# A change to a kernel

A Trainium2 kernel in Tile for eight cores. Each change is traced through the code before it is run; then its result is given, and at the end why.

## The kernel

This version passes the check below.

~~~python
import math
import concourse.bass as bass
import concourse.tile as tile
from concourse import mybir
from concourse.masks import make_identity
AF = mybir.ActivationFunctionType
ALU = mybir.AluOpType
BF = mybir.dt.bfloat16
F32 = mybir.dt.float32
I16 = mybir.dt.int16
I32 = mybir.dt.int32
ET = mybir.EngineType
EPS = 1e-5
AXES = ("core_a", "core_b", "hbm")
def input_shard_spec():
    return {"adj": (AXES, None), "x": (AXES, None), "L0_gnn_beta": (AXES,)}
def kernel(tc, ins, outs):
    nc = tc.nc
    G = [list(range(8))]
    out = outs[0]
    E, D, H, T = 8, 128, 256, 4
    C_DE = math.sqrt(math.pi) / 2.0
    R2 = math.sqrt(2.0)
    YMIN = -15840
    TINY = 2.0 ** -100
    with (
        tc.tile_pool(name="big", bufs=1) as big,
        tc.tile_pool(name="wk", bufs=2) as wk,
        tc.tile_pool(name="sm", bufs=2) as sm,
        tc.tile_pool(name="ps", bufs=1, space=bass.MemoryType.PSUM) as ps,
        nc.allow_non_contiguous_dma(reason="small parameter loads"),
        tc.manual_schedule(engines={ET.Activation, ET.DVE, ET.PE, ET.Pool}),
    ):
        V, S, P, PE = nc.vector, nc.scalar, nc.gpsimd, nc.tensor
        adjT = big.tile([128, 8, 4, 512], BF, name="adjT")
        adjN = {}
        adjv = ins["adj"][:].rearrange("(a p) c -> p a c", p=128)
        x = ins["x"]
        xt = big.tile([128, 4, 128], BF, name="xt")
        xp = big.tile([128, 4, 128], BF, name="xp")
        def load_adj(eng, k):
            adjN[k] = wk.tile([128, 4, 512], BF, name="adjN", bufs=4)
            eng.dma_start(adjN[k][:], adjv[:, :, k * 512:(k + 1) * 512])
        nc.sync.dma_start(xt[:], x[:, :].rearrange("(t p) f -> p t f", p=128))
        load_adj(S, 0)
        S.preload_act_table_set("natural_log_exp_and_others")
        for k in range(1, 8):
            load_adj(nc.sync, k)
        P.dma_start(xp[:], x[:, :].rearrange("(p t) f -> p t f", t=4))
        Kb = big.tile([128, 128], BF, name="Kb")
        P.dma_start(Kb[:], ins["L0_gnn_kernel"][:, :])
        gbias = big.tile([128, 128], BF, name="gbias")
        P.dma_start(gbias[:], ins["L0_gnn_bias"][:].unsqueeze(0).to_broadcast([128, 128]))
        bown = big.tile([128, 4], BF, name="bown")
        P.dma_start(bown[:], ins["L0_gnn_beta"][:].rearrange("(t p) -> p t", p=128))
        gam = big.tile([128, 2], BF, name="gam")
        P.dma_start(gam[:, 0:1], ins["L0_ffn_gamma"][:].unsqueeze(1))
        P.dma_start(gam[:, 1:2], ins["L0_ffn_beta"][:].unsqueeze(1))
        cst = big.tile([128, 4], F32, name="cst")
        V.memset(cst[:, 2:3], math.e)
        V.memset(cst[:, 3:4], -R2)
        V.memset(cst[:, 0:1], EPS)
        V.memset(cst[:, 1:2], -0.5)
        ident = big.tile([128, 128], BF, name="ident")
        make_identity(nc, ident[:])
        M0 = big.tile([128, 128], BF, name="M0")
        P.affine_select(out=M0[:], in_=ident[:], pattern=[[0, 128]], compare_op=ALU.is_ge,
                        fill=-1.0, base=126, channel_multiplier=-1)
        P.memset(M0[:, 127:128], 0.0)
        e127 = big.tile([1, 128], BF, name="e127")
        P.memset(e127[:], 0.0)
        P.memset(e127[:, 127:128], 1.0)
        raw = {}
        Wmsg = big.tile([128, 128], BF, name="Wmsg")
        Bm = big.tile([128, 128], BF, name="Bm")
        def small_loads():
            for l, nm in ((0, "L0_ffn"), (1, "L1_ffn")):
                wr = big.tile([128, E], BF, name=f"wr_{l}")
                P.dma_start(wr[:], ins[nm + ("_Wr" if l == 0 else "_Wg")][:, :])
                b1 = big.tile([1, E * H], BF, name=f"b1_{l}")
                P.dma_start(b1[:], ins[nm + "_b1"][:].flatten().unsqueeze(0))
                br = big.tile([1, 2, E], BF, name=f"br_{l}")
                if l == 0:
                    P.dma_start(br[:, 0, :], ins[nm + "_br"][:].unsqueeze(0))
                else:
                    P.dma_start(br[:, 0, :], ins[nm + "_bg"][:].unsqueeze(0))
                    P.dma_start(br[:, 1, :], ins[nm + "_bias"][:].unsqueeze(0))
                b2 = big.tile([E, D], BF, name=f"b2_{l}")
                P.dma_start(b2[:], ins[nm + "_b2"][:, :])
                w1 = wk.tile([128, E, H], BF, name="w1", bufs=1)
                nc.sync.dma_start(w1[:], ins[nm + "_W1"][:].rearrange("e d h -> d e h"))
                w2 = big.tile([128, E, 2, D], BF, name=f"w2_{l}")
                nc.sync.dma_start(w2[:], ins[nm + "_W2"][:].rearrange("e (p k) d -> p e k d", k=2))
                raw[l] = (w1, wr, b1, br, w2, b2)
            nc.sync.dma_start(Wmsg[:], ins["L1_gnn_W"][:, :])
            nc.sync.dma_start(Bm[:], ins["L1_gnn_B"][:].unsqueeze(0).to_broadcast([128, 128]))
        misc = ps.tile([128, 512], F32, name="misc", tag="misc")
        pt_v = misc[:, 0:128].bitcast(BF).rearrange("p (t f) -> p t f", t=2)
        lg_v = misc[:, 128:144].rearrange("p (t f) -> p t f", t=2)
        fr_v = misc[:, 144:152]
        pb_v = misc[:, 256:512].rearrange("p (t f) -> p t f", t=2)
        POS = [0, 2, 3, 4, 5, 6, 1, 7]
        L = big.tile([128, 8, 4, 4, 128], BF, name="L")
        uP = [big.tile([128, 2, 4, 4, 128], F32, name=f"u{c}")[:] for c in range(2)]
        uP.append(adjT[:, 2:6].rearrange("p a b c -> p (a b c)").bitcast(F32)
                  .rearrange("p (u a t b) -> p u a t b", u=2, a=4, t=4))
        SRC = [POS[q // 4] * 4 + q % 4 for q in range(32)]
        def transp(k):
            tp = ps.tile([128, 4, 512], BF, name="tp", tag="h", bufs=2)
            for jt in range(4):
                for it in range(4):
                    PE.transpose(tp[:, jt, it * 128:(it + 1) * 128], adjN[k][:, it, jt * 128:(jt + 1) * 128], ident[:])
            V.tensor_scalar(adjT[:, k], tp[:], TINY, None, ALU.max)
        def w_ln(q):
            S.activation(L[:, q].rearrange("q j t p -> q j p t"),
                         adjT[:, POS[q]].rearrange("q j (p t) -> q j p t", t=4), AF.Ln)
            a = L[:, q].bitcast(I16)
            V.tensor_scalar(a, a, YMIN, None, ALU.min)
        def w_exp(q):
            S.activation(uP[q // 2][:, q % 2], L[:, q], AF.Exp, bias=0.0, scale=-1.0)
        def w_de(c, h):
            o = L[:, 2 * c:2 * c + 2, :, 2 * h:2 * h + 2, :].rearrange("q u j t p -> q (u j) t p")
            if c < 3:
                i = uP[c][:, :, :, 2 * h:2 * h + 2, :].rearrange("q u j t p -> q (u j) t p")
                S.activation(o, i, AF.Derivative_Erf, bias=cst[:, 3:4], scale=R2)
            else:
                S.activation(o, o, AF.Derivative_Erf, bias=0.0, scale=R2)
        def newton(q, t):
            r = adjT[:, POS[q]].rearrange("q j (p t) -> q t j p", t=4)[:, t]
            y0 = wk.tile([128, 4, 128], BF, name="n_y", bufs=2)
            a = wk.tile([128, 4, 128], F32, name="n_a", bufs=1)
            b = wk.tile([128, 4, 128], F32, name="n_b", bufs=1)
            o = L[:, q, :, t, :]
            P.tensor_scalar(y0[:].bitcast(I16), r.bitcast(I16), -1.0, 32498.0, ALU.mult, ALU.add)
            yield
            P.tensor_tensor(a[:], r, y0[:], ALU.mult)
            yield
            P.tensor_scalar(a[:], a[:], 1.0, -1.5, ALU.mult, ALU.add)
            yield
            P.tensor_tensor(b[:], a[:], a[:], ALU.mult)
            yield
            P.tensor_scalar(b[:], b[:], 1.0, 0.75, ALU.mult, ALU.add)
            yield
            P.tensor_tensor(a[:], b[:], y0[:], ALU.mult)
            yield
            P.tensor_scalar(o, a[:], -1.0, 1.0, ALU.mult, ALU.add)
            yield
        def newton_all(items):
            for q, t in items:
                yield from newton(q, t)
        def y_min(q, h):
            a = L[:, q, :, 2 * h:2 * h + 2, :].bitcast(I16)
            V.tensor_scalar(a, a, YMIN, None, ALU.min)
        nw = newton_all([(6, t) for t in range(4)] + [(7, t) for t in range(4)])
        def pool_steps(n):
            for _ in range(n):
                next(nw, None)
        xn = big.tile([128, 4, 128], BF, name="xn")
        st = sm.tile([128, 4, 6], F32, name="st")
        mv = sm.tile([128, 4, 2], F32, name="mv")
        rs0 = sm.tile([128, 4], F32, name="rs0")
        for t in range(4):
            V.bn_stats(st[:, t, :], xt[:, t, :])
        for t in range(4):
            V.bn_aggr(mv[:, t, :], st[:, t, :])
        S.activation(rs0[:], mv[:, :, 1], AF.Ln, bias=cst[:, 0:1], scale=1.0)
        S.activation(rs0[:], rs0[:], AF.Exp, bias=0.0, scale=-0.5)
        for t in range(4):
            V.tensor_scalar(xn[:, t, :], xt[:, t, :], mv[:, t, 0:1], rs0[:, t:t + 1], ALU.subtract, ALU.mult)
        V.memset(xn[:, :, 127:128], 1.0)
        xall = big.tile([128, 8, 4, 128], BF, name="xall")
        with tc.collective(replica_groups=G, shared_outs=[xall[:]], sems=1) as cc:
            n = cc.remote_dma_broadcast_einops(xall[:], xn[:], remote_sem=cc.sems[0], repeat="R p t f -> S p R t f")
            cc.wait_inc(cc.sems[0], n, acquire=[xall[:]])
        small_loads()
        transp(0)
        w_ln(0)
        transp(1)
        w_exp(0)
        Kf = big.tile([128, 129], BF, name="Kf")
        p = ps.tile([128, 128], F32, name="p_k", tag="y", bufs=2)
        PE.matmul(p[:], lhsT=M0[:], rhs=Kb[:], start=True, stop=True)
        V.tensor_copy(Kf[:, 0:128], p[:])
        V.tensor_copy(Kf[:, 128:129], ident[:, 127:128])
        dg = big.tile([128, 4, 128], BF, name="dg")
        for t in range(4):
            V.tensor_scalar(dg[:, t, :], ident[:], bown[:, t:t + 1], None, ALU.mult)
        xb = big.tile([128, 4, 128], F32, name="xb")
        P.tensor_tensor(xb[:], xp[:], gbias[:].unsqueeze(1).to_broadcast([128, 4, 128]), ALU.add)
        A0 = big.tile([128, 128], BF, name="A0")
        V.tensor_scalar(A0[:], M0[:], gam[:, 0:1], None, ALU.mult)
        V.tensor_copy(A0[:, 127:128], gam[:, 1:2])
        agg = ps.tile([128, 512], F32, name="agg", tag="acc")
        aggv = agg[:].rearrange("f (p t) -> f t p", t=4)
        def l0(k):
            for jt in range(4):
                j = 4 * k + jt
                PE.matmul(agg[:], lhsT=xall[:, k, jt, :], rhs=adjT[:, k, jt, :], start=(j == 0), stop=(j == 31),
                          skip_group_check=True)
        pool_steps(14)
        transp(2)
        w_ln(1)
        w_exp(1)
        transp(3)
        w_ln(2)
        w_exp(2)
        l0(0)
        for t in range(4):
            PE.matmul(agg[:, t * 128:(t + 1) * 128], lhsT=xn[:, t, :], rhs=dg[:, t, :], start=False, stop=False,
                      skip_group_check=True)
        transp(4)
        w_ln(3)
        w_exp(3)
        l0(1)
        transp(5)
        l0(2)
        transp(6)
        l0(3)
        transp(7)
        l0(4)
        l0(5)
        pool_steps(12)
        Wf, Wr2 = {}, {}
        def fold_r(l):
            w1, wr, b1, br, w2, b2 = raw[l]
            Wf[l] = big.tile([128, E, H], BF, name=f"W1f_{l}")
            Wr2[l] = big.tile([128, 2, E], BF, name=f"Wrf_{l}")
            A = A0 if l == 0 else M0
            p = fr_v
            PE.matmul(p, lhsT=A[:], rhs=wr[:], start=True, stop=False)
            if l == 1:
                PE.matmul(p, lhsT=e127[:], rhs=br[:, 1, :], start=False, stop=False)
            PE.matmul(p, lhsT=e127[:], rhs=br[:, 0, :], start=False, stop=True)
            V.tensor_copy(Wr2[l][:, 0, :], p)
            V.tensor_tensor(Wr2[l][:, 1, :], p, Wr2[l][:, 0, :], ALU.subtract)
        def fold_q(l, qs):
            w1, wr, b1, br, w2, b2 = raw[l]
            A = A0 if l == 0 else M0
            w1v = w1[:].rearrange("p e h -> p (e h)")
            W1v = Wf[l][:].rearrange("p e h -> p (e h)")
            for q in qs:
                p = ps.tile([128, 512], F32, name="p_fold", tag="y", bufs=2)
                PE.matmul(p[:], lhsT=A[:], rhs=w1v[:, q * 512:(q + 1) * 512], start=True, stop=False)
                PE.matmul(p[:], lhsT=e127[:], rhs=b1[:, q * 512:(q + 1) * 512], start=False, stop=True)
                V.tensor_copy(W1v[:, q * 512:(q + 1) * 512], p[:])
        fold_r(0)
        l0(6)
        fold_q(0, (0, 1))
        l0(7)
        aggs = big.tile([128, 4, 128], BF, name="aggs")
        V.tensor_copy(aggs[:], aggv)
        w_ln(4)
        w_exp(4)
        w_ln(5)
        w_exp(5)
        ko = ps.tile([128, 4, 256], F32, name="ko", tag="h", bufs=2)
        for t in range(4):
            PE.matmul(ko[:, t, 0:129], lhsT=aggs[:, t, :], rhs=Kf[:],
                      start=(t % 2 == 0), stop=(t % 2 == 1), skip_group_check=True)
        sc = big.tile([128, 4], F32, name="sc")
        V.reciprocal(sc[:], ko[:, :, 128])
        x1 = wk.tile([128, 4, 128], F32, name="x1", tag="xx", bufs=2)
        x2 = wk.tile([128, 4, 128], F32, name="x2", tag="xx", bufs=2)
        class LN:
            def __init__(self, lname, hf, double, ones_col):
                self.hf, self.double, self.n = hf, double, 127 if ones_col else 128
                self.s = sm.tile([128, 2, 6], F32, name="ln_s")
                self.mv = sm.tile([128, 2, 2], F32, name="ln_mv")
                self.rs = sm.tile([128, 2], F32, name="ln_rs")
                self.z = wk.tile([128, 2, 128], BF, name="z", bufs=4)
                if ones_col:
                    P.memset(self.z[:, :, 127:128], 1.0)
                self.lname = lname
            def stats(self, xin):
                self.x = xin
                for t in range(2):
                    V.bn_stats(self.s[:, t, :], xin[:, t, :])
                for t in range(2):
                    V.bn_aggr(self.mv[:, t, :], self.s[:, t, :])
                V.tensor_scalar(self.rs[:], self.mv[:, :, 1], (1.0 + EPS) if self.double else 1.0,
                                EPS * EPS if self.double else EPS, ALU.mult, ALU.add)
                P.tensor_tensor(self.rs[:], self.rs[:], cst[:, 1:2].to_broadcast([128, 2]), ALU.pow)
            def apply(self):
                n = self.n
                for t in range(2):
                    V.tensor_scalar(self.z[:, t, 0:n], self.x[:, t, 0:n], self.mv[:, t, 0:1], self.rs[:, t:t + 1],
                                    ALU.subtract, ALU.mult)
            def transpose(self, dst):
                p = pt_v
                for t in range(2):
                    PE.transpose(p[:, t, :], self.z[:, t, :], ident[:])
                V.tensor_copy(dst, p)
        class MoE:
            def __init__(self, l, hf, func):
                self.l, self.hf, self.func = l, hf, func
                self.zT = wk.tile([128, 2, 128], BF, name="zT", bufs=2)
                self.g = sm.tile([128, 2, 8], F32, name="g")
                self.acc = sm.tile([128, 2, 128], F32, name="macc")
                self.h, self.y = {}, {}
            def logits(self):
                self.lg = lg_v
                for t in range(2):
                    for k in range(2):
                        PE.matmul(self.lg[:, t, :], lhsT=self.zT[:, t, :], rhs=Wr2[self.l][:, k, :],
                                  start=(k == 0), stop=(k == 1), skip_group_check=True)
            def gate(self):
                def bc(a):
                    return a.unsqueeze(2).to_broadcast([128, 2, 8])
                srt = sm.tile([128, 2, 8], F32, name="srt")
                ls = sm.tile([128, 2, 8], F32, name="ls")
                th = sm.tile([128, 2], F32, name="th")
                wlo = sm.tile([128, 2], F32, name="wlo")
                g, g2 = self.g, sm.tile([128, 2, 8], F32, name="g2")
                self.gb = sm.tile([128, 2, 8], BF, name="gb")
                V.tensor_copy(ls[:], self.lg)
                for t in range(2):
                    V.max(srt[:, t, :], ls[:, t, :])
                V.tensor_tensor(g[:], ls[:], bc(srt[:, :, 0]), ALU.is_ge)
                V.tensor_tensor(g2[:], ls[:], bc(srt[:, :, 1]), ALU.is_ge)
                if self.l == 0:
                    V.tensor_tensor(th[:], srt[:, :, 0], srt[:, :, 1], ALU.subtract)
                    S.activation(th[:], th[:], AF.Tanh, bias=0.0, scale=0.5)
                    V.tensor_scalar(wlo[:], th[:], -0.5, 0.5, ALU.mult, ALU.add)
                else:
                    ex = sm.tile([128, 2], F32, name="ex")
                    V.tensor_tensor(ex[:], srt[:, :, 1], srt[:, :, 0], ALU.subtract)
                    P.tensor_tensor(ex[:], cst[:, 2:3].to_broadcast([128, 2]), ex[:], ALU.pow)
                    V.tensor_scalar(wlo[:], ex[:], 1.0, None, ALU.add)
                    V.reciprocal(wlo[:], wlo[:])
                    V.tensor_tensor(ex[:], ex[:], wlo[:], ALU.mult)
                    V.tensor_tensor(th[:], wlo[:], ex[:], ALU.subtract)
                    wlo = ex
                V.tensor_tensor(g[:], g[:], bc(th[:]), ALU.mult)
                V.tensor_tensor(g[:], g[:], bc(wlo[:]), ALU.add)
                V.tensor_tensor(g[:], g[:], g2[:], ALU.mult)
                V.tensor_copy(self.gb[:], g[:])
            def base_pe(self):
                gT = sm.tile([8, 2, 128], BF, name="gT")
                for t in range(2):
                    PE.transpose(pt_v[0:8][:, t, :], self.gb[:, t, :], ident[:])
                V.tensor_copy(gT[:], pt_v[0:8])
                for t in range(2):
                    PE.matmul(pb_v[:, t, :], lhsT=gT[:, t, :], rhs=raw[self.l][5][:], start=True, stop=True,
                              skip_group_check=True)
            def base_add(self):
                V.tensor_tensor(self.acc[:], pb_v, self.acc[:], ALU.add)
            def H(self, s):
                ph = self.h[s] = ps.tile([128, 2, 2, 256], F32, name="ph", tag="h", bufs=2)
                for e in range(2):
                    for k in range(2):
                        PE.matmul(ph[:, e, k, :], lhsT=Wf[self.l][:, 2 * s + e, k::2],
                                  rhs=self.zT[:].rearrange("f t p -> f (t p)"), start=True, stop=True,
                                  skip_group_check=True)
            def A(self, s):
                ph = self.h[s]
                self.h[s] = wk.tile([128, 2, 2, 256], BF, name="hT", bufs=3)
                S.activation(self.h[s][:], ph[:], self.func)
            def Y(self, s):
                py = self.y[s] = ps.tile([128, 2, 2, 128], F32, name="py", tag="y", bufs=2)
                for e in range(2):
                    for t in range(2):
                        for k in range(2):
                            PE.matmul(py[:, e, t, :], lhsT=self.h[s][:, e, k, t * 128:(t + 1) * 128],
                                      rhs=raw[self.l][4][:, 2 * s + e, k, :], start=(k == 0), stop=(k == 1),
                                      skip_group_check=True)
            def C(self, s, last=None):
                for e in range(2):
                    for t in range(2):
                        ee = 2 * s + e
                        o = last[:, t, :] if (ee == 7) else self.acc[:, t, :]
                        i = self.x[:, t, :] if (ee == 0) else self.acc[:, t, :]
                        V.scalar_tensor_tensor(o, self.y[s][:, e, t, :], self.g[:, t, ee:ee + 1], i,
                                               ALU.mult, ALU.add)
        ln = [LN("a", hf, True, True) for hf in range(2)]
        m = [MoE(0, hf, AF.Gelu) for hf in range(2)]
        for hf in range(2):
            for t in (2 * hf, 2 * hf + 1):
                V.scalar_tensor_tensor(x1[:, t, :], ko[:, t, 0:128], sc[:, t:t + 1], xb[:, t, :], ALU.mult, ALU.add)
            m[hf].x = x1[:, 2 * hf:2 * hf + 2, :]
            ln[hf].stats(m[hf].x)
            pool_steps(2)
        S.preload_act_table_set("gelu_and_others")
        ln[0].apply()
        ln[0].transpose(m[0].zT[:])
        m[0].logits()
        m[0].H(0)
        ln[1].apply()
        m[0].gate()
        m[0].A(0)
        m[0].H(1)
        ln[1].transpose(m[1].zT[:])
        m[0].A(1)
        fold_q(0, (2,))
        m[0].Y(0)
        m[0].H(2)
        m[0].C(0)
        fold_q(0, (3,))
        m[0].A(2)
        m[0].base_pe()
        m[0].Y(1)
        m[0].H(3)
        m[0].C(1)
        m[0].base_add()
        m[1].logits()
        m[0].A(3)
        m[0].Y(2)
        m[1].H(0)
        m[1].gate()
        m[0].C(2)
        m[1].A(0)
        m[0].Y(3)
        m[1].H(1)
        m[0].C(3, x2[:, 0:2, :])
        lnb = [LN("b", hf, False, False) for hf in range(2)]
        m[1].A(1)
        m[1].base_pe()
        m[1].Y(0)
        m[1].H(2)
        pool_steps(8)
        lnb[0].stats(x2[:, 0:2, :])
        m[1].C(0)
        lnb[0].apply()
        m[1].base_add()
        m[1].A(2)
        m[1].Y(1)
        m[1].H(3)
        m[1].C(1)
        z2T = big.tile([128, 4, 128], BF, name="z2T")
        z2v = z2T[:].rearrange("f a b -> f (a b)").rearrange("f (p t) -> f t p", t=4)
        lnb[0].transpose(z2v[:, 0:2, :])
        m[1].A(3)
        m[1].Y(2)
        m[1].C(2)
        m[1].Y(3)
        m[1].C(3, x2[:, 2:4, :])
        pool_steps(5)
        lnb[1].stats(x2[:, 2:4, :])
        Bc = big.tile([128, 128], F32, name="Bc")
        P.tensor_scalar(Bc[:], Bm[:], C_DE, 0.0, ALU.mult, ALU.add)
        lnb[1].apply()
        lnb[1].transpose(z2v[:, 2:4, :])
        for q in (6, 7):
            y_min(q, 0)
        pm = ps.tile([128, 4, 128], F32, name="pm", tag="y", bufs=2)
        for t in range(4):
            PE.matmul(pm[:, t, :], lhsT=z2T[:, t, :], rhs=Wmsg[:], start=True, stop=True, skip_group_check=True)
        msg = big.tile([128, 4, 128], BF, name="msg")
        V.scalar_tensor_tensor(msg[:], pm[:], C_DE, Bc[:].unsqueeze(1).to_broadcast([128, 4, 128]), ALU.mult, ALU.add)
        every = big.tile([128, 8, 4, 128], BF, name="every")
        with tc.collective(replica_groups=G, shared_outs=[every[:]], sems=1) as cc:
            n = cc.remote_dma_broadcast_einops(every[:], msg[:], remote_sem=cc.sems[0], repeat="R p t f -> S p R t f")
            cc.wait_inc(cc.sems[0], n, acquire=[every[:]])
        pool_steps(100)
        fold_r(1)
        fold_q(1, range(4))
        for q in (6, 7):
            y_min(q, 1)
        for c in range(4):
            w_de(c, 0)
        po = ps.tile([128, 4, 128], F32, name="po", tag="acc")
        def gnn(hf, cs):
            for q in [c * 8 + k for c in cs for k in range(8)]:
                for t in (2 * hf, 2 * hf + 1):
                    PE.matmul(po[:, t, :], lhsT=L[:, q // 4, q % 4, t, :],
                              rhs=every[:, SRC[q] // 4, SRC[q] % 4, :], start=(q == 0 and t == 2 * hf),
                              stop=(q == 31 and t == 2 * hf + 1), skip_group_check=True)
        x3 = wk.tile([128, 4, 128], F32, name="x3", tag="xx", bufs=2)
        ln = [LN("c", hf, False, True) for hf in range(2)]
        m = [MoE(1, hf, AF.Relu) for hf in range(2)]
        yo = [big.tile([128, 2, 128], BF, name=f"yo{h}") for h in range(2)]
        fin = [big.tile([128, 8, 2, 128], BF, name=f"fin{h}") for h in range(2)]
        def x3_ln(hf):
            r = slice(2 * hf, 2 * hf + 2)
            m[hf].x = x3[:, r, :]
            V.tensor_tensor(x3[:, r, :], po[:, r, :], x2[:, r, :], ALU.add)
            ln[hf].stats(x3[:, r, :])
            ln[hf].apply()
        gnn(0, range(4))
        x3_ln(0)
        w_de(0, 1)
        w_de(1, 1)
        gnn(1, (0,))
        ln[0].transpose(m[0].zT[:])
        m[0].logits()
        m[0].H(0)
        m[0].H(1)
        m[0].gate()
        w_de(2, 1)
        m[0].A(0)
        w_de(3, 1)
        m[0].A(1)
        gnn(1, (1, 2))
        m[0].Y(0)
        m[0].C(0)
        gnn(1, (3,))
        x3_ln(1)
        m[0].H(2)
        m[0].Y(1)
        m[0].base_pe()
        m[0].H(3)
        m[0].A(2)
        m[0].A(3)
        m[0].C(1)
        ln[1].transpose(m[1].zT[:])
        m[1].logits()
        m[1].H(0)
        m[0].Y(2)
        m[1].gate()
        m[0].base_add()
        m[0].C(2)
        m[0].Y(3)
        m[1].A(0)
        m[1].H(1)
        m[0].C(3, yo[0])
        m[1].A(1)
        m[1].Y(0)
        m[1].H(2)
        m[1].base_pe()
        m[1].C(0)
        m[1].base_add()
        m[1].A(2)
        m[1].Y(1)
        m[1].H(3)
        m[1].C(1)
        m[1].A(3)
        m[1].Y(2)
        m[1].C(2)
        m[1].Y(3)
        m[1].C(3, yo[1])
        with tc.collective(replica_groups=G, shared_outs=[f[:] for f in fin], sems=2) as cc:
            for h in range(2):
                n = cc.remote_dma_broadcast_einops(fin[h][:], yo[h][:], remote_sem=cc.sems[h],
                                                   repeat="R p t f -> S p R t f")
                cc.wait_inc(cc.sems[h], n, acquire=[fin[h][:]])
        ov = out[:].rearrange("(r p t) f -> p r t f", p=128, r=8)
        for h in range(2):
            (nc.sync, nc.scalar)[h].dma_start(ov[:, :, 2 * h:2 * h + 2, :], fin[h][:])
~~~

## The check

Each version is built for the chip and then run in the instruction-level simulator with its race detector on. The run must end, and the outputs must be finite and agree with the reference within bounds. A version can fail by a data race, a semaphore race, a deadlock, NaN or inf, wrong values, a read of memory that it has not written, or a refusal by the build. The simulator fills memory that was never written with NaN and refuses most reads of bytes that still belong to an earlier tile. Tile gives a tile its slot at its first write; tiles of one tag take their slots in the order in which the code first writes them, while other ready work may be reordered; a deadlock over slots is found when the kernel is built.

## Change 1, to the kernel above

~~~diff
--- before.py
+++ after.py
@@ -29,7 +29,7 @@
         tc.tile_pool(name="sm", bufs=2) as sm,
         tc.tile_pool(name="ps", bufs=1, space=bass.MemoryType.PSUM) as ps,
         nc.allow_non_contiguous_dma(reason="small parameter loads"),
-        tc.manual_schedule(engines={ET.Activation, ET.DVE, ET.PE, ET.Pool}),
+        tc.manual_schedule(engines={ET.Activation, ET.DVE, ET.PE, ET.Pool, ET.SP}),
     ):
         V, S, P, PE = nc.vector, nc.scalar, nc.gpsimd, nc.tensor
         adjT = big.tile([128, 8, 4, 512], BF, name="adjT")
@@ -47,6 +47,10 @@
         for k in range(1, 8):
             load_adj(nc.sync, k)
         P.dma_start(xp[:], x[:, :].rearrange("(p t) f -> p t f", t=4))
+        xn = big.tile([128, 4, 128], BF, name="xn")
+        xall = big.tile([128, 8, 4, 128], BF, name="xall")
+        xcc = tc.collective(replica_groups=G, shared_outs=[xall[:]], sems=1)
+        cc0 = xcc.__enter__()
         Kb = big.tile([128, 128], BF, name="Kb")
         P.dma_start(Kb[:], ins["L0_gnn_kernel"][:, :])
         gbias = big.tile([128, 128], BF, name="gbias")
@@ -76,17 +80,17 @@
         def small_loads():
             for l, nm in ((0, "L0_ffn"), (1, "L1_ffn")):
                 wr = big.tile([128, E], BF, name=f"wr_{l}")
-                P.dma_start(wr[:], ins[nm + ("_Wr" if l == 0 else "_Wg")][:, :])
+                nc.sync.dma_start(wr[:], ins[nm + ("_Wr" if l == 0 else "_Wg")][:, :])
                 b1 = big.tile([1, E * H], BF, name=f"b1_{l}")
-                P.dma_start(b1[:], ins[nm + "_b1"][:].flatten().unsqueeze(0))
+                nc.sync.dma_start(b1[:], ins[nm + "_b1"][:].flatten().unsqueeze(0))
                 br = big.tile([1, 2, E], BF, name=f"br_{l}")
                 if l == 0:
-                    P.dma_start(br[:, 0, :], ins[nm + "_br"][:].unsqueeze(0))
+                    nc.sync.dma_start(br[:, 0, :], ins[nm + "_br"][:].unsqueeze(0))
                 else:
-                    P.dma_start(br[:, 0, :], ins[nm + "_bg"][:].unsqueeze(0))
-                    P.dma_start(br[:, 1, :], ins[nm + "_bias"][:].unsqueeze(0))
+                    nc.sync.dma_start(br[:, 0, :], ins[nm + "_bg"][:].unsqueeze(0))
+                    nc.sync.dma_start(br[:, 1, :], ins[nm + "_bias"][:].unsqueeze(0))
                 b2 = big.tile([E, D], BF, name=f"b2_{l}")
-                P.dma_start(b2[:], ins[nm + "_b2"][:, :])
+                nc.sync.dma_start(b2[:], ins[nm + "_b2"][:, :])
                 w1 = wk.tile([128, E, H], BF, name="w1", bufs=1)
                 nc.sync.dma_start(w1[:], ins[nm + "_W1"][:].rearrange("e d h -> d e h"))
                 w2 = big.tile([128, E, 2, D], BF, name=f"w2_{l}")
@@ -99,11 +103,11 @@
         lg_v = misc[:, 128:144].rearrange("p (t f) -> p t f", t=2)
         fr_v = misc[:, 144:152]
         pb_v = misc[:, 256:512].rearrange("p (t f) -> p t f", t=2)
-        POS = [0, 2, 3, 4, 5, 6, 1, 7]
+        POS = [0, 1, 3, 4, 5, 6, 2, 7]
         L = big.tile([128, 8, 4, 4, 128], BF, name="L")
         uP = [big.tile([128, 2, 4, 4, 128], F32, name=f"u{c}")[:] for c in range(2)]
-        uP.append(adjT[:, 2:6].rearrange("p a b c -> p (a b c)").bitcast(F32)
-                  .rearrange("p (u a t b) -> p u a t b", u=2, a=4, t=4))
+        uP.append(adjT[:].rearrange("p a b c -> p (a b c)").bitcast(F32)[:, 0:6144]
+                  .rearrange("p (u a t b) -> p u a t b", u=2, a=6, t=4)[:, :, 0:4])
         SRC = [POS[q // 4] * 4 + q % 4 for q in range(32)]
         def transp(k):
             tp = ps.tile([128, 4, 512], BF, name="tp", tag="h", bufs=2)
@@ -114,14 +118,15 @@
         def w_ln(q):
             S.activation(L[:, q].rearrange("q j t p -> q j p t"),
                          adjT[:, POS[q]].rearrange("q j (p t) -> q j p t", t=4), AF.Ln)
+        def w_min(q):
             a = L[:, q].bitcast(I16)
             V.tensor_scalar(a, a, YMIN, None, ALU.min)
         def w_exp(q):
             S.activation(uP[q // 2][:, q % 2], L[:, q], AF.Exp, bias=0.0, scale=-1.0)
         def w_de(c, h):
-            o = L[:, 2 * c:2 * c + 2, :, 2 * h:2 * h + 2, :].rearrange("q u j t p -> q (u j) t p")
+            o = L[:, 2 * c:2 * c + 2, :, 2 * h:2 * h + 2, :].rearrange("q u j t p -> q u j (t p)")
             if c < 3:
-                i = uP[c][:, :, :, 2 * h:2 * h + 2, :].rearrange("q u j t p -> q (u j) t p")
+                i = uP[c][:, :, :, 2 * h:2 * h + 2, :].rearrange("q u j t p -> q u j (t p)")
                 S.activation(o, i, AF.Derivative_Erf, bias=cst[:, 3:4], scale=R2)
             else:
                 S.activation(o, o, AF.Derivative_Erf, bias=0.0, scale=R2)
@@ -145,17 +150,26 @@
             yield
             P.tensor_scalar(o, a[:], -1.0, 1.0, ALU.mult, ALU.add)
             yield
+        def newton_dve(q, t):
+            r = adjT[:, POS[q]].rearrange("q j (p t) -> q t j p", t=4)[:, t]
+            y0 = wk.tile([128, 4, 128], BF, name="n_y2", bufs=1)
+            a = wk.tile([128, 4, 128], F32, name="n_a2", bufs=1)
+            b = wk.tile([128, 4, 128], F32, name="n_b2", bufs=1)
+            V.tensor_scalar(y0[:].bitcast(I16), r.bitcast(I16), -1.0, 32498.0, ALU.mult, ALU.add)
+            V.tensor_tensor(a[:], r, y0[:], ALU.mult)
+            V.scalar_tensor_tensor(b[:], a[:], -3.0, a[:], ALU.add, ALU.mult)
+            V.scalar_tensor_tensor(a[:], b[:], 3.0, y0[:], ALU.add, ALU.mult)
+            V.tensor_scalar(L[:, q, :, t, :], a[:], -1.0, 1.0, ALU.mult, ALU.add)
         def newton_all(items):
             for q, t in items:
                 yield from newton(q, t)
         def y_min(q, h):
             a = L[:, q, :, 2 * h:2 * h + 2, :].bitcast(I16)
             V.tensor_scalar(a, a, YMIN, None, ALU.min)
-        nw = newton_all([(6, t) for t in range(4)] + [(7, t) for t in range(4)])
+        nw = newton_all([(6, t) for t in range(4)] + [(7, t) for t in range(2)])
         def pool_steps(n):
             for _ in range(n):
                 next(nw, None)
-        xn = big.tile([128, 4, 128], BF, name="xn")
         st = sm.tile([128, 4, 6], F32, name="st")
         mv = sm.tile([128, 4, 2], F32, name="mv")
         rs0 = sm.tile([128, 4], F32, name="rs0")
@@ -168,58 +182,10 @@
         for t in range(4):
             V.tensor_scalar(xn[:, t, :], xt[:, t, :], mv[:, t, 0:1], rs0[:, t:t + 1], ALU.subtract, ALU.mult)
         V.memset(xn[:, :, 127:128], 1.0)
-        xall = big.tile([128, 8, 4, 128], BF, name="xall")
-        with tc.collective(replica_groups=G, shared_outs=[xall[:]], sems=1) as cc:
-            n = cc.remote_dma_broadcast_einops(xall[:], xn[:], remote_sem=cc.sems[0], repeat="R p t f -> S p R t f")
-            cc.wait_inc(cc.sems[0], n, acquire=[xall[:]])
+        n = cc0.remote_dma_broadcast_einops(xall[:], xn[:], remote_sem=cc0.sems[0], repeat="R p t f -> S p R t f")
+        cc0.wait_inc(cc0.sems[0], n, acquire=[xall[:]])
+        xcc.__exit__(None, None, None)
         small_loads()
-        transp(0)
-        w_ln(0)
-        transp(1)
-        w_exp(0)
-        Kf = big.tile([128, 129], BF, name="Kf")
-        p = ps.tile([128, 128], F32, name="p_k", tag="y", bufs=2)
-        PE.matmul(p[:], lhsT=M0[:], rhs=Kb[:], start=True, stop=True)
-        V.tensor_copy(Kf[:, 0:128], p[:])
-        V.tensor_copy(Kf[:, 128:129], ident[:, 127:128])
-        dg = big.tile([128, 4, 128], BF, name="dg")
-        for t in range(4):
-            V.tensor_scalar(dg[:, t, :], ident[:], bown[:, t:t + 1], None, ALU.mult)
-        xb = big.tile([128, 4, 128], F32, name="xb")
-        P.tensor_tensor(xb[:], xp[:], gbias[:].unsqueeze(1).to_broadcast([128, 4, 128]), ALU.add)
-        A0 = big.tile([128, 128], BF, name="A0")
-        V.tensor_scalar(A0[:], M0[:], gam[:, 0:1], None, ALU.mult)
-        V.tensor_copy(A0[:, 127:128], gam[:, 1:2])
-        agg = ps.tile([128, 512], F32, name="agg", tag="acc")
-        aggv = agg[:].rearrange("f (p t) -> f t p", t=4)
-        def l0(k):
-            for jt in range(4):
-                j = 4 * k + jt
-                PE.matmul(agg[:], lhsT=xall[:, k, jt, :], rhs=adjT[:, k, jt, :], start=(j == 0), stop=(j == 31),
-                          skip_group_check=True)
-        pool_steps(14)
-        transp(2)
-        w_ln(1)
-        w_exp(1)
-        transp(3)
-        w_ln(2)
-        w_exp(2)
-        l0(0)
-        for t in range(4):
-            PE.matmul(agg[:, t * 128:(t + 1) * 128], lhsT=xn[:, t, :], rhs=dg[:, t, :], start=False, stop=False,
-                      skip_group_check=True)
-        transp(4)
-        w_ln(3)
-        w_exp(3)
-        l0(1)
-        transp(5)
-        l0(2)
-        transp(6)
-        l0(3)
-        transp(7)
-        l0(4)
-        l0(5)
-        pool_steps(12)
         Wf, Wr2 = {}, {}
         def fold_r(l):
             w1, wr, b1, br, w2, b2 = raw[l]
@@ -243,15 +209,68 @@
                 PE.matmul(p[:], lhsT=A[:], rhs=w1v[:, q * 512:(q + 1) * 512], start=True, stop=False)
                 PE.matmul(p[:], lhsT=e127[:], rhs=b1[:, q * 512:(q + 1) * 512], start=False, stop=True)
                 V.tensor_copy(W1v[:, q * 512:(q + 1) * 512], p[:])
+        agg = ps.tile([128, 512], F32, name="agg", tag="acc")
+        aggv = agg[:].rearrange("f (p t) -> f t p", t=4)
+        def l0(k):
+            for jt in range(4):
+                j = 4 * k + jt
+                PE.matmul(agg[:], lhsT=xall[:, k, jt, :], rhs=adjT[:, k, jt, :], start=(j == 0), stop=(j == 31),
+                          skip_group_check=True)
+        transp(0)
+        w_ln(0)
+        transp(1)
+        w_ln(1)
+        w_min(0)
+        transp(2)
+        w_exp(0)
+        w_min(1)
+        transp(3)
+        w_ln(2)
+        w_exp(1)
+        pool_steps(8)
+        xb = big.tile([128, 4, 128], F32, name="xb")
+        P.tensor_tensor(xb[:], xp[:], gbias[:].unsqueeze(1).to_broadcast([128, 4, 128]), ALU.add)
+        Kf = big.tile([128, 129], BF, name="Kf")
+        p = ps.tile([128, 128], F32, name="p_k", tag="y", bufs=2)
+        PE.matmul(p[:], lhsT=M0[:], rhs=Kb[:], start=True, stop=True)
+        V.tensor_copy(Kf[:, 0:128], p[:])
+        V.tensor_copy(Kf[:, 128:129], ident[:, 127:128])
+        dg = big.tile([128, 4, 128], BF, name="dg")
+        for t in range(4):
+            V.tensor_scalar(dg[:, t, :], ident[:], bown[:, t:t + 1], None, ALU.mult)
+        A0 = big.tile([128, 128], BF, name="A0")
+        V.tensor_scalar(A0[:], M0[:], gam[:, 0:1], None, ALU.mult)
+        V.tensor_copy(A0[:, 127:128], gam[:, 1:2])
+        pool_steps(9)
+        l0(0)
+        for t in range(4):
+            PE.matmul(agg[:, t * 128:(t + 1) * 128], lhsT=xn[:, t, :], rhs=dg[:, t, :], start=False, stop=False,
+                      skip_group_check=True)
+        w_min(2)
+        transp(4)
+        w_ln(3)
+        w_exp(2)
+        l0(1)
+        w_min(3)
+        transp(5)
+        w_ln(4)
+        w_exp(3)
+        l0(2)
+        transp(6)
+        l0(3)
+        w_min(4)
+        transp(7)
+        w_ln(5)
+        w_exp(4)
+        l0(4)
+        l0(5)
         fold_r(0)
         l0(6)
         fold_q(0, (0, 1))
         l0(7)
         aggs = big.tile([128, 4, 128], BF, name="aggs")
         V.tensor_copy(aggs[:], aggv)
-        w_ln(4)
-        w_exp(4)
-        w_ln(5)
+        w_min(5)
         w_exp(5)
         ko = ps.tile([128, 4, 256], F32, name="ko", tag="h", bufs=2)
         for t in range(4):
@@ -378,7 +397,7 @@
                 V.scalar_tensor_tensor(x1[:, t, :], ko[:, t, 0:128], sc[:, t:t + 1], xb[:, t, :], ALU.mult, ALU.add)
             m[hf].x = x1[:, 2 * hf:2 * hf + 2, :]
             ln[hf].stats(m[hf].x)
-            pool_steps(2)
+            pool_steps(1)
         S.preload_act_table_set("gelu_and_others")
         ln[0].apply()
         ln[0].transpose(m[0].zT[:])
@@ -416,7 +435,7 @@
         m[1].base_pe()
         m[1].Y(0)
         m[1].H(2)
-        pool_steps(8)
+        pool_steps(10)
         lnb[0].stats(x2[:, 0:2, :])
         m[1].C(0)
         lnb[0].apply()
@@ -433,14 +452,12 @@
         m[1].C(2)
         m[1].Y(3)
         m[1].C(3, x2[:, 2:4, :])
-        pool_steps(5)
+        pool_steps(3)
         lnb[1].stats(x2[:, 2:4, :])
         Bc = big.tile([128, 128], F32, name="Bc")
         P.tensor_scalar(Bc[:], Bm[:], C_DE, 0.0, ALU.mult, ALU.add)
         lnb[1].apply()
         lnb[1].transpose(z2v[:, 2:4, :])
-        for q in (6, 7):
-            y_min(q, 0)
         pm = ps.tile([128, 4, 128], F32, name="pm", tag="y", bufs=2)
         for t in range(4):
             PE.matmul(pm[:, t, :], lhsT=z2T[:, t, :], rhs=Wmsg[:], start=True, stop=True, skip_group_check=True)
@@ -452,9 +469,14 @@
             cc.wait_inc(cc.sems[0], n, acquire=[every[:]])
         pool_steps(100)
         fold_r(1)
-        fold_q(1, range(4))
+        fold_q(1, (0, 1))
+        for q in (6, 7):
+            y_min(q, 0)
+        for t in (2, 3):
+            newton_dve(7, t)
         for q in (6, 7):
             y_min(q, 1)
+        fold_q(1, (2, 3))
         for c in range(4):
             w_de(c, 0)
         po = ps.tile([128, 4, 128], F32, name="po", tag="acc")
~~~

### Trace

**Step 1. The hunks in order.**
- `manual_schedule` gains `ET.SP`, so the SP queue keeps program order.
- `xn` and `xall` are created earlier, and the first collective is entered by hand before the `Kb` load.
- Seven loads in `small_loads` move from `P` to `nc.sync`: `wr`, `b1`, three `br` rows or pairs, and `b2`.
- `POS` becomes `[0, 1, 3, 4, 5, 6, 2, 7]`. `uP[2]` becomes a gapped view of `adjT`.
- `w_ln` loses its clamp, which becomes `w_min`. `w_de` keeps `u` and `j` apart and merges `(t p)`.
- `newton_dve` adds tags `n_y2`, `n_a2`, `n_b2`. The Pool list shrinks to six items.
- The layer-0 aggregation block is reordered, and the `pool_steps` counts change.
- The late `y_min(q, 0)` moves after `pool_steps(100)`, with `newton_dve(7, 2)` and `newton_dve(7, 3)` behind it, and `fold_q(1, ...)` is split around them.

**Step 2. The SP order.** Could in-order SP close a cycle through slots? The queue holds `xt`, adj 1 to 7, the layer-0 loads, the layer-1 loads, `Wmsg`, `Bm`, and later the output. With `bufs=4`, adj 4 needs the slot of adj 0, freed by `transp(0)`; adj 7 needs `transp(3)`. Those transposes need adj 0 to 3 only and stand on PE ahead of `l0(0)`, so they do not need `xall`. Even if the unseen collective code used SP behind adj 7, `transp(3)` would not wait on it.

The second slot wait is `w1` with `bufs=1`. The layer-1 load waits for `fold_q(0, (3,))`. What runs before that fold needs `wr_0`, `b1_0`, `br_0`, `b2_0`, `w1_0` and `w2_0`, all queued ahead of it. Behind it stand `w2_1`, `Wmsg` and `Bm`, first read by layer-1 MoE, `pm` and `Bc`, all later in code. No cycle forms.

**Step 3. The moved loads on HWDGE.** The Trainium skill says a casting DMA needs GpSimd. Would `nc.sync.dma_start(wr[:], ...)` cast? The input dtypes are not printed in the reference lines. `x`, `adj`, `W1`, `W2`, `L1_gnn_W` and the bias `L1_gnn_B` already go through `nc.sync` into BF tiles, so inputs of both kinds arrive as bf16. Different dtypes for the router and biases remain a small unseen risk. Each row is contiguous and short, far from the 65,535-descriptor limit.

**Step 4. The early collective.** `xall` has no reader or writer before the broadcast. The remote send still follows `V.memset(xn[:, :, 127:128], 1.0)`, and `wait_inc(..., acquire=[xall[:]])` and `__exit__` come before any `l0`. The body now spans local loads, memsets, `make_identity` and the layer norm; none of them reads `xall`, and none waits on a peer. What entering emits is not printed. Every core takes the same path, so an early ready signal announces a buffer nobody else uses.

**Step 5. The new alias.** `adjT` has 8 blocks of 2048 bf16, which is 1024 fp32 each. The first 6144 fp32 are blocks 0 to 5. With `u=2, a=6, t=4`, `b` is 6144/48 = 128 and the `u` step is 3072. Taking `0:4` of `a` gives 2048 fp32: `u=0` covers blocks 0 and 1, `u=1` covers blocks 3 and 4. Blocks 2, 5, 6 and 7 stay untouched.
- `w_exp(4)` overwrites blocks 0 and 1. Their readers `w_ln(0)`, `w_ln(1)`, `l0(0)` and `l0(1)` are all earlier in code.
- `w_exp(5)` overwrites 3 and 4. Their readers `w_ln(2)`, `w_ln(3)`, `l0(3)` and `l0(4)` are earlier.
- Newton reads block `POS[6] = 2` and `POS[7] = 7`, which no alias covers.

So every reader of the old bytes precedes the write, and Tile supplies the cross-engine waits.

**Step 6. Permutation.** `SRC` is built from the new `POS`. For q = 24 the pair is `L[:, 6, 0]` with source 2·4+0 = 8, so `every[:, 2, 0]`, matching block 2. For q = 4 it is `L[:, 1]` with `every[:, 1]`. They agree.

**Step 7. Ln, clamp, Exp order.** Each `w_ln(q)` follows its transpose: 0/0, 1/1, 2/3, 3/4, 4/5, 5/6, the last issued after `transp(7)`. Each `w_min(q)` lies between `w_ln(q)` and `w_exp(q)`: for q = 0, `w_ln(0)`, `w_min(0)`, `w_exp(0)`; for q = 3, `w_min(3)` follows `l0(1)` and `w_exp(3)` follows `transp(5)`; for q = 5, both follow `aggs`. None is missing.

On DVE, `w_min(2)` waits for `w_ln(2)`, which needs only `transp(3)`'s copy, issued before it. `tp` with two slots frees through DVE copies in the same order. No wait points forward.

**Step 8. `w_de` shapes.** In `L`, t step 128 and p step 1 merge to a run of 256; u step is 2048, j step 512. In `uP[2]`, u steps 3072 and j 512. Both operands are [128, 2, 4, 256], three free dims, as many as `w_ln` uses. Partition stays dim 0.

**Step 9. Newton split.** The Pool list holds 6·7 = 42 steps. Before `transp(7)` there are 8+9 = 17, all in q = 6, which needs block 2; `transp(2)` precedes the first 8. Later counts 1+1+10+3 reach 32, inside (7,0), after `transp(7)`. Then `pool_steps(100)` issues the remaining ten.

In `newton_dve`, with v = r·y0, b = (v−3)v and a = (b+3)y0 = (v²−3v+3)y0. Pool forms (v−1.5)²+0.75, the same polynomial. The fp32 ALU keeps the int16 seed exact. The operands are SBUF tiles and immediates. One slot per tag is reused by t = 3 after t = 2 on the same engine, with Tile's waits.

**Step 10. Are clamps complete before reading?** `y_min(6, 0)` and `y_min(7, 0)` cover t = 0, 1, written by Pool steps issued already. `y_min(7, 1)` covers t = 2, 3, after `newton_dve`. `w_de(3, 0)` and `w_de(3, 1)` follow. Each slice is written and clamped once.

**Step 11. Space.** New tags cost 1024+2048+2048 = 5120 B. Sums with 32-byte padding: `big` 161376, `wk` 39936 before, `sm` 4416; total 205728. With the addition it is 210848, against 208 KiB = 212992. That leaves 2144 B, so it fits unless unseen reservations exceed that. PSUM stays at 1+4+2+1 = 8 banks.

**Step 12. Accumulation and folds.** `l0(0)` still starts `agg` with `start=(j == 0)`, before the `dg` matmuls with `start=False`; `l0(7)` still stops. `xb`, `Kf`, `dg` and `A0` are written before `fold_r(0)`, `ko` and `x1`. Splitting `fold_q(1, ...)` keeps all four quarters before `H`.

**Step 13. Weighing.** No certain fault is met. Remaining doubts are the 2144 B margin, the unseen collective builder, and input dtypes on the moved loads. The riskiest new access is `w_exp(5)` writing blocks 3 and 4 of `adjT`; it is closed by `l0(4)` standing before it and by the gap `[:, :, 0:4]` that spares block 2. The forecast is a pass.

Verdict before the run: it passes the check (chance of passing: 85 in 100).

### Result

The version passed the check.

## Why change 1 passed

A near version produced NaN or inf:

~~~text
concourse.bass_interp.WorkerFailure: Worker process crashed during simulation: 1 (exit code 1), 2 (exit code 1), 5 (exit code 1), 6 (exit code 1), 7 (exit code 1)
Worker 1 raised bass_rust.NonfiniteError: adjT_108 has 1 nan elements, 0.00152587890625%
(The other workers' errors are in this exception's `raised`, and on stderr.)
~~~

From that version to this one:

~~~diff
--- before.py
+++ after.py
@@ -107,6 +107,6 @@
         L = big.tile([128, 8, 4, 4, 128], BF, name="L")
         uP = [big.tile([128, 2, 4, 4, 128], F32, name=f"u{c}")[:] for c in range(2)]
-        uP.append(adjT[:, 3:7].rearrange("p a b c -> p (a b c)").bitcast(F32)
-                  .rearrange("p (u a t b) -> p u a t b", u=2, a=4, t=4))
+        uP.append(adjT[:].rearrange("p a b c -> p (a b c)").bitcast(F32)[:, 0:6144]
+                  .rearrange("p (u a t b) -> p u a t b", u=2, a=6, t=4)[:, :, 0:4])
         SRC = [POS[q // 4] * 4 + q % 4 for q in range(32)]
         def transp(k):
@@ -125,7 +125,7 @@
             S.activation(uP[q // 2][:, q % 2], L[:, q], AF.Exp, bias=0.0, scale=-1.0)
         def w_de(c, h):
-            o = L[:, 2 * c:2 * c + 2, :, 2 * h:2 * h + 2, :].rearrange("q u j t p -> q (u j) t p")
+            o = L[:, 2 * c:2 * c + 2, :, 2 * h:2 * h + 2, :].rearrange("q u j t p -> q u j (t p)")
             if c < 3:
-                i = uP[c][:, :, :, 2 * h:2 * h + 2, :].rearrange("q u j t p -> q (u j) t p")
+                i = uP[c][:, :, :, 2 * h:2 * h + 2, :].rearrange("q u j t p -> q u j (t p)")
                 S.activation(o, i, AF.Derivative_Erf, bias=cst[:, 3:4], scale=R2)
             else:
~~~

The easiest break was `w_exp(4)`, which stands before `l0(4)` and `l0(5)` while those still read `adjT`. The view `[:, 0:6144]` with `a=6` and `[:, :, 0:4]` puts `u=0` on blocks 0 and 1, whose readers `w_ln(0)`, `w_ln(1)`, `l0(0)` and `l0(1)` are all issued earlier. It puts `u=1` on blocks 3 and 4, and `w_exp(5)` comes after `l0(7)`. Block 2, which Newton still reads, lies in the gap.

The near version used `adjT[:, 3:7]`. There `u=0` is blocks 3 and 4, so `w_exp(4)` wrote fp32 over block 4 before `l0(4)` read it as bf16. The message fits: 1 element at 0.00152587890625% means 65536 elements, which is 128 × 512, the shape of `rhs=adjT[:, k, jt, :]`. The message names no instruction, but the code leaves only `l0(4)`: the Newton reads of the same size take blocks 2 and 7, which `adjT[:, 3:7]` does not cover, `l0(3)` stands before `w_exp(4)`, and `l0(5)` and `l0(6)` stand before `w_exp(5)`.

Tile orders conflicting accesses as the code writes them, so the near version had no race, only wrong bytes. That rule comes from the code and Tile's dependency tracking. The gap also makes the `u` step 3072 instead of 4 × 512, so `(u j)` no longer merges; `q u j (t p)` follows from it.

On a chip. No chip run of this version is shown, and a pass in the simulator leaves that open.

The trace in hindsight. The forecast was right. Step 5 decided it: it worked out blocks 0, 1, 3 and 4 and placed every reader before the write. Step 1 is false in "Seven loads in `small_loads` move": six statements moved, making nine loads over the two layers. Step 2 is false in listing `b2_0` among what runs before `fold_q(0, (3,))` needs: its first reader, `m[0].base_pe()`, stands after that fold, and the absence of a cycle does not depend on it. Recounted, the other numbers hold: 42 Pool steps, 32 before `pool_steps(100)`, 210848 B against 212992 B. Step 13 ranked `w_exp(5)` riskiest, while the near run points to `w_exp(4)`, which step 5 had also closed. The result settles the doubts over dtypes, the 2144 B margin and the hand-entered collective, for the simulator. Steps 3, 4 and 11 rested in part on unseen dtypes, builder code and reservations.

To carry over. When a scratch view is laid over a buffer still in use, compute which blocks each write covers, and check that every reader of those blocks stands earlier in the code. Ordering by Tile keeps such a write free of races but does not keep the old data.
